# A change to a kernel

A Trainium2 kernel in raw Bass. Each change is traced through the code before it is run; then its result is given, and at the end why.

## The inputs

From the reference program:

~~~python
kernel_name = 'mk_xattn_ffn_d4_seqx_r8_a664a6'
~~~

The reference program's inputs, by name, type and shape:

~~~text
x: float32 [8, 128, 128]
ctx_1024: float32 [8, 128, 128]
mask_Bx1xSxS2_bk0: bool [8, 1, 128, 128]
L0_xattn_Wq: float32 [128, 128]
L0_xattn_Wk: float32 [128, 128]
L0_xattn_Wv: float32 [128, 128]
L0_xattn_Wo: float32 [128, 128]
L0_ffn_Ws: float32 [128, 8]
L0_ffn_bs: float32 [8]
L0_ffn_W1: float32 [8, 128, 512]
L0_ffn_b1: float32 [8, 512]
L0_ffn_W2: float32 [8, 512, 128]
L0_ffn_b2: float32 [8, 128]
L1_xattn_W_q: float32 [128, 128]
L1_xattn_W_k: float32 [128, 128]
L1_xattn_W_v: float32 [128, 128]
L1_xattn_W_proj: float32 [128, 128]
L1_xattn_b_proj: float32 [128]
L1_ffn_w_gate: float32 [384, 128]
L1_ffn_w_up: float32 [384, 128]
L1_ffn_w_down: float32 [128, 384]
L2_xattn_Wq: float32 [128, 128]
L2_xattn_bq: float32 [128]
L2_xattn_Wkv: float32 [128, 256]
L2_xattn_bkv: float32 [256]
L2_xattn_Wo: float32 [128, 128]
L2_xattn_bo: float32 [128]
L2_ffn_centroids: float32 [8, 128]
L2_ffn_ln_g: float32 [8, 128]
L2_ffn_ln_b: float32 [8, 128]
L2_ffn_W1: float32 [8, 128, 512]
L2_ffn_b1: float32 [8, 512]
L2_ffn_W2: float32 [8, 512, 128]
L2_ffn_b2: float32 [8, 128]
L3_xattn_Wq: float32 [16, 128, 8]
L3_xattn_bq: float32 [16, 8]
L3_xattn_Wk: float32 [16, 128, 8]
L3_xattn_bk: float32 [16, 8]
L3_xattn_Wv: float32 [16, 128, 8]
L3_xattn_bv: float32 [16, 8]
L3_xattn_Wo: float32 [128, 128]
L3_xattn_bo: float32 [128]
L3_ffn_routers: float32 [4, 128, 16]
L3_ffn_W1: float32 [16, 128, 512]
L3_ffn_W2: float32 [16, 512, 128]
~~~

## The kernel

This version passes the check below. Parts that the changes do not touch are left out, as marked.

~~~python
import concourse.bass as bass
from concourse import mybir
from contextlib import ExitStack
F32 = mybir.dt.float32
BF16 = mybir.dt.bfloat16
I32 = mybir.dt.int32
U32 = mybir.dt.uint32
U8 = mybir.dt.uint8
ALU = mybir.AluOpType
ACT = mybir.ActivationFunctionType
AX = mybir.AxisListType
P = 128
B = 8
D = 128
# ... lines 15 to 18 left out
F = 512
FC = F // P
QF = 384
QC = QF // P
E8, E16 = 8, 16
SB = 64
NG = 16
XG = 8
GS = E16 * SB // P
NG8 = 12
ORDER = [g for n in range(GS) for g in (n, GS + n)]
ORDER8 = [g for n in range(E8 * SB // P) for g in (n, GS + n)] + list(range(GS + E8 * SB // P, 2 * GS))
# ... lines 31 to 54 left out
        self.before, self.par = before, par
# ... lines 56 to 64 left out
def build(nc, a, out):
    ctx = ExitStack()
    with ctx:
        def sb(name, shape, dt=F32):
            return ctx.enter_context(nc.sbuf_tensor(name, shape, dt))
        sems = {}
        def S(name):
            if name not in sems:
                sems[name] = ctx.enter_context(nc.semaphore(name))
            return sems[name]
        def due(n):
            return not (isinstance(n, int) and n <= 0)
        x = sb("x", [P, B, D])
        xn = sb("xn", [P, B, D])
# ... lines 79 to 85 left out
        o_sb = sb("o_sb", [P, D])
        oT = sb("oT", [P, P])
        scr = sb("scr", [P, 3 * QC * B * P])
        PT = [scr[:, 0:2048].rearrange("p (c n) -> p c n", c=2), scr[:, 6144:8192].rearrange("p (c n) -> p c n", c=2)]
        QT = scr[:, 2048:4096].rearrange("p (c b q) -> p c b q", c=2, b=B)
        Km = scr[:, 4096:6144].rearrange("p (u c v k) -> p u c v k", u=2, c=2, v=HV)
        work = scr[0:E8, 4096:5120]
        brow = scr[0:2 * 8, 4096:4096 + P].rearrange("p (h r) -> p h r", h=HC)
        craw = scr[:, 0:B * D].rearrange("p (b d) -> p b d", b=B)
        fill = sb("fill", [P, B, P], BF16)
        mask8 = sb("mask8", [P, B, P], U8)
        wq = sb("wq", [P, 4, H, ROWS])
        wk = sb("wk", [P, 4, H, ROWS])
        wv = sb("wv", [P, 4, D])
        wo = sb("wo", [P, 4, D])
        bcol = sb("bcol", [P, 8, 2])
        bv = sb("bv", [P, 2, D])
        bo = sb("bo", [P, 3, D])
        ident = sb("ident", [P, P])
        identb = sb("identb", [P, P], BF16)
        tri = sb("tri", [P, P], BF16)
        ones = sb("ones", [P, P])
        onesb = sb("onesb", [P, P], BF16)
        hmask = sb("hmask", [P, HC])
        hmask4 = sb("hmask4", [P, HV])
        ind = sb("ind", [P, 2, 2, HC * P], BF16)
        half = sb("half", [P, B])
        spare = sb("spare", [P, 1])
        stats = sb("stats", [P, B, 6])
        mv = sb("mv", [P, B, 2])
        rstd = sb("rstd", [P, B])
        big = sb("big", [P, 4 * E8 * F])
        wraw = big[:, 2 * E8 * F:2 * E8 * F + 1280].rearrange("p (n d) -> p n d", n=10)
        wqr = big[:, 2 * E8 * F + 1280:2 * E8 * F + 2432].rearrange("p (n k) -> p n k", n=3)
        W1 = {0: big[:, 0:E8 * F], 2: big[:, 2 * E8 * F:3 * E8 * F], 3: big[:, 0:E16 * F]}
# ... lines 121 to 128 stand in the diff
        b8 = sb("b8", [E8, F])
        e8w = sb("e8w", [E8, 3, D])
        rw = sb("rw", [P, 2, E8])
        rw16 = sb("rw16", [P, NT, E16])
        bs8 = sb("bs8", [P, E8])
        lg = sb("lg", [P, B * E16])
        lt = sb("lt", [P, B * E16])
        ohb = sb("ohb", [P, B * E16], BF16)
        r1 = sb("r1", [P, B])
        wtop = sb("wtop", [P, B])
        erev = sb("erev", [P, E16])
        c1 = sb("c1", [P, E16])
        c2 = sb("c2", [P, E16])
        ci = sb("ci", [P, E16], I32)
        slotf = sb("slotf", [P, B])
        slot = sb("slot", [P, B], I32)
        jrow = sb("jrow", [1, NG])
        iot = scr[:, 8448:8448 + P].bitcast(I32)
        iotp = sb("iotp", [P, 1], I32)
        lanes = sb("lanes", [P, P], BF16)
        row = sb("row", [P, 1])
        tiles = sb("tiles", [P, B])
        rowi = sb("rowi", [P, NG], I32)
        groups = sb("groups", [P, NG], BF16)
        far = sb("far", [P, E16])
        blank = sb("blank", [P, 2, NG], BF16)
        jcmp = scr[0:1, 7040:7040 + NG * E16].rearrange("p (j e) -> p j e", j=NG)
        bef = sb("bef", [1, NG])
        be = sb("be", [1, NG], I32)
        lane = sb("lane", [P, B])
        group = sb("group", [P, B])
        tok2 = sb("tok2", [P, B, 2], BF16)
        w3 = sb("w3", [P, B, 3], BF16)
# ... lines 162 to 164 left out
        xs = sb("xs", [P, 2, D])
        xsT = sb("xsT", [P, 2, P])
        hb = sb("hb", [P, F])
        oU = hb
        hs = sb("hs", [P, F])
        hT = sb("hT", [P, F])
        ys = sb("ys", [P, 2, D])
# ... lines 172 to 181 left out
        b1z = hT[:, 0:FC * E8 * (2 * E8 - 1)].rearrange("p (c e z) -> p c e z", c=FC, e=E8)
        KTf = KT[:, :, :, :].rearrange("p c b k -> p (c b k)")
        W1d = [KTf[:, 0:2 * F], KTf[:, 2 * F:4 * F], scr[:, 7296:7296 + 2 * F]]
# ... lines 185 to 194 left out
        xn_d = nc.dram_tensor("xn_d", (B * P + P, D), F32, kind="Internal").ap()
        ya_d = nc.dram_tensor("ya_d", (B * P + NG * P, D), F32, kind="Internal").ap()
        yb_d = nc.dram_tensor("yb_d", (B * P + NG * P, D), F32, kind="Internal").ap()
# ... lines 198 to 210 left out
        bank = [psum[:, n, :] for n in range(8)]
# ... lines 212 to 226 left out
        def pool_attention(pool, L):
            n0 = B * L
            def masked_keys(i):
                for c in range(2):
                    if i >= 2:
                        pool.wait_ge(S(f"weights_ps{c}"), n0 + i - 1)
                    pool.tensor_tensor(Km[:, i % 2, c, :, :], KT[:, c, i, :].unsqueeze(1).to_broadcast([P, HV, P]),
                                       hmask4[:, :].unsqueeze(2).to_broadcast([P, HV, P]), ALU.mult
# ... lines 235 to 238 left out
        def act_xnT(act, m):
            for n in range(2):
                act.wait_ge(S("xnT_ps"), 2 * m + n + 1)
                act.activation(xnT[:, 512 * n:512 * n + 512], bank[n], ACT.Copy).then_inc(S("xnT_copied"), 1)
        def act_attention(act, L):
# ... lines 244 to 250 left out
            def exp(i, c):
# ... lines 252 to 254 left out
                act.activation(PT[i % 2][:, c, :], pair(weights_unit(i, c)), ACT.Exp, scale=SCALE
                               ).then_inc(S(f"exp{c}"), 1)
            def copy_oU(i):
# ... lines 258 to 260 left out
                act.activation(oU[:, :], bank[6], ACT.Copy).then_inc(S("oU_copied"), 1)
            def copy_oT(i):
                act.wait_ge(S("oT_ps"), n0 + i + 1)
                act.activation(oT[:, :], bank[7][:, 0:P], ACT.Copy).then_inc(S("oT_copied"), 1)
# ... lines 265 to 291 left out
        def dve_attention(dve, link, L):
# ... lines 293 to 317 left out
            def normalise(i):
                dve.wait_ge(S("avs_ps"), n0 + i + 1)
                link(dve, dve.reciprocal(rs[:, :].unsqueeze(2), avs[:, :, DH:DH + 1]))
                dve.tensor_tensor(o_sb[:, :].rearrange("p (h d) -> p h d", h=H), avs[:, :, 0:DH],
                                  rs[:, :].unsqueeze(2).to_broadcast([P, H, DH]), ALU.mult
# ... lines 323 to 369 left out
        def pe_attention(pe, L):
# ... lines 371 to 377 left out
            if L == 2:
                pe.wait_ge(S("x_quantised"), 2)
                pe.wait_ge(S("b2_folded"), 1)
# ... lines 381 to 387 left out
            def scores(i, c):
# ... lines 389 to 398 left out
                if L == 1:
                    for r in range(2):
                        ins = pe.matmul(bank[u + r].rearrange("p (j k) -> p j k", j=4), identb[:, :],
                                        fill[:, i, :].unsqueeze(1).to_broadcast([P, 4, P]),
# ... lines 403 to 419 left out
            def weights(i, c):
# ... lines 421 to 434 left out
                for r in range(2):
# ... lines 436 to 440 left out
                    if L == 1:
                        ins = pe.matmul(bank[u + r].rearrange("p (j k) -> p j k", j=4), fill[:, i, :],
                                        identb[:, :].unsqueeze(1).to_broadcast([P, 4, P]),
# ... lines 444 to 528 left out
        def pe_blocks(pe, m):
            n0 = m.before
            w1, w2 = W1[m.layer], W2[m.layer]
            def tokens(j, p):
                pe.wait_ge(S(f"gathered{p}"), m.stored(j, p) + 16)
                if due(n0 + j):
                    pe.wait_ge(S("xsT_copied"), n0 + j)
                pe.transpose(bank[0][:, 0:P], xs[:, p, :], ident[:, :]).then_inc(S("xsT_ps"), 1)
            def hidden(j, p):
                e = expert(pe, m, j)
                pe.wait_ge(S("xsT_copied"), n0 + j + 1)
                pe.matmul(bank[1], xsT[:, p, :], w1[:, bass.ds(e * F, F)], start=True, stop=True
                          ).then_inc(S("h_ps"), 1)
            def transposes(j):
# ... lines 543 to 545 left out
                for c in range(FC):
# ... lines 547 to 554 left out
            def outputs(j, p):
# ... lines 556 to 559 left out
                for c in range(FC):
                    ins = pe.matmul(bank[3][:, 0:D], hT[:, P * c:P * c + P], w2[:, bass.ds(e * F + P * c, D)],
                                    start=c == 0, stop=c == FC - 1)
# ... lines 563 to 586 left out
        def dve_blocks(dve, link, m):
# ... lines 588 to 593 left out
            def copy_xsT(j, p):
# ... lines 595 to 597 left out
                dve.tensor_copy(xsT[:, p, :], bank[0][:, 0:P]).then_inc(S("xsT_copied"), 1)
# ... lines 599 to 605 left out
            def outputs(j, p):
# ... lines 607 to 613 left out
                dve.tensor_tensor(ys[:, p, :], bank[3][:, 0:D], bias, ALU.add).then_inc(S("y_ready"), 1)
# ... lines 615 to 631 left out
        def pe_counts(pe, k, E):
            pe.wait_ge(S("onehot"), k.route + 1)
            pe.matmul(bank[5][:, 0:B * E], tri[:, :], ohb[:, 0:B * E], start=True, stop=False)
            for b in range(B - 1):
                n = B - 1 - b
                pe.matmul(bank[5][:, E * b + E:B * E].rearrange("p (b e) -> p b e", b=n), onesb[:, :],
                          ohb[:, E * b:E * b + E].unsqueeze(1).to_broadcast([P, n, E]),
# ... lines 639 to 643 left out
        def dve_softmax(dve, link, k, E, bias=None):
# ... lines 645 to 648 left out
            else:
                link(dve, dve.tensor_tensor(v(lg), v(bank[4]), bias.unsqueeze(1).to_broadcast([P, B, E]), ALU.add))
            link(dve, dve.tensor_reduce(r1[:, :].unsqueeze(2), v(lg), AX.X, ALU.max))
            dve.tensor_tensor(v(lg), v(lg), r1[:, :].unsqueeze(2).to_broadcast([P, B, E]), ALU.subtract
                              ).then_inc(S("logits_shifted"), 1)
            dve.wait_ge(S("logits_exp"), k.exps + 1)
            link(dve, dve.tensor_reduce(r1[:, :].unsqueeze(2), v(lt), AX.X, ALU.add))
            link(dve, dve.reciprocal(r1[:, :], r1[:, :]))
            return dve.tensor_tensor(v(lt), v(lt), r1[:, :].unsqueeze(2).to_broadcast([P, B, E]), ALU.mult)
# ... lines 658 to 713 left out
        def dve_quantised_weights(dve, link):
            v = wqr[:, :, :].rearrange("p n (k i) -> p (n k) i", i=32)
            wide = lambda t: t[:, :].unsqueeze(2).to_broadcast([P, 36, 32])
            flat = wqr[:, :, :].rearrange("p n k -> p (n k)")
            dve.wait_ge(S("ld_wqr"), 48)
            link(dve, dve.tensor_reduce(wsc[:, :].unsqueeze(2), v, AX.X, ALU.max, apply_absolute_value=True))
            link(dve, dve.tensor_scalar(wsc[:, :], wsc[:, :], 1.0 / WMAX, TINY, ALU.mult, ALU.max))
            link(dve, dve.reciprocal(wrc[:, :], wsc[:, :]))
            link(dve, dve.tensor_tensor(v, v, wide(wrc), ALU.mult))
            link(dve, dve.tensor_scalar(flat, flat, WMAX, -WMAX - 1.0, ALU.min, ALU.max))
            link(dve, dve.tensor_scalar(flat, flat, MAGIC, MAGIC, ALU.add, ALU.subtract))
            dve.tensor_tensor(v, v, wide(wsc), ALU.mult).then_inc(S("wq4"), 1)
        def pe_later_weights(pe):
            pe.wait_ge(S("ld_wt"), 64)
            for n in range(4):
                ins = pe.transpose(bank[2][:, P * n:P * n + P], wraw[:, 6 + n, :], ident[:, :])
            ins.then_inc(S("wt_ps"), 1)
            pe.wait_ge(S("ld_e8w"), 48)
            for n in range(3):
                ins = pe.transpose(bank[3][:, E8 * n:E8 * n + E8], e8w[:, n, :], ident[0:E8, 0:E8])
            ins.then_inc(S("e8w_ps"), 1)
            pe.wait_ge(S("wq4"), 1)
            pe.wait_ge(S("xnT_copied"), 4)
            for n in range(3):
                for t in range(QC):
                    ins = pe.transpose(bank[[0, 1, 5][n]][:, P * t:P * t + P], wqr[:, n, P * t:P * t + P], ident[:, :])
                ins.then_inc(S("wq4T_ps"), 1)
            pe.wait_ge(S("wq4T"), 3)
            pe.wait_ge(S("e8w_copied"), 1)
            pe.wait_ge(S("wt_copied"), 1)
        def act_later_weights(act):
            act.wait_ge(S("wt_ps"), 1)
            for n, dst in enumerate((wq[:, 1, :, 0:DH], wk[:, 1, :, 0:DH])):
                act.activation(dst, bank[2][:, P * n:P * n + P].rearrange("p (h d) -> p h d", h=H), ACT.Copy)
            act.activation(wv[:, 1, :], bank[2][:, 2 * P:3 * P], ACT.Copy)
# ... lines 749 to 754 stand in the diff
                act.activation(wqT[:, n, :], bank[[0, 1, 5][n]][:, 0:QF], ACT.Copy).then_inc(S("wq4T"), 1)
        def scale_of(k):
            return qs[:, k, :] if k < 3 else qo[:, k - 3, :]
        def dve_scale(dve, link, k, unit=None):
            if unit is not None:
                link(dve, dve.tensor_scalar(am[:, 4:5], unit, 1.0 / QMAX, None, ALU.mult))
            dst = scale_of(k)
            dve.wait_ge(S("max_all_ps"), k + 1)
            link(dve, dve.tensor_reduce(am[:, 5:6], bank[7][:, 0:P], AX.X, ALU.max))
            by = 1.0 / QMAX if unit is None else am[:, 4:5]
            link(dve, dve.tensor_scalar(dst[:, 0:1], am[:, 5:6], by, TINY, ALU.mult, ALU.max))
            ins = dve.reciprocal(dst[:, 1:2], dst[:, 0:1])
            if unit is not None:
                link(dve, ins)
                ins = dve.tensor_scalar(dst[:, 1:2], dst[:, 1:2], unit, None, ALU.mult)
            ins.then_inc(S("q_scale"), 1)
            dve.wait_ge(S("q_scale"), k + 1)
            return dst
        def pe_scale(pe, k):
            pe.wait_ge(S("row_max"), k + 1)
            pe.matmul(bank[7][:, 0:P], am[:, 6:7].to_broadcast([P, P]), ident[:, :], start=True, stop=True
                      ).then_inc(S("max_all_ps"), 1)
        def dve_quantised(dve, link):
            dve.memset(magic, MAGIC)
            dve.memset(unmagic, -MAGIC)
            dve.wait_ge(S("xn_ready"), 32)
            dve.tensor_reduce(am[:, 6:7], xn[:, :, :].rearrange("p b d -> p (b d)"), AX.X, ALU.max,
                              apply_absolute_value=True).then_inc(S("row_max"), 1)
            qx = dve_scale(dve, link, 0)
            h0, h1 = xnT[:, 0:512], xnT[:, 512:1024]
            dve.wait_ge(S("xnT_ps"), 7)
            link(dve, dve.tensor_scalar(h0, bank[0], qx[:, 1:2], MAGIC, ALU.mult, ALU.add))
# ... lines 787 to 802 left out
            qu = dve_scale(dve, link, 2, qx[:, 0:1])
            for c in range(QC):
                v = QV[:, c, :]
                dve.wait_ge(S("gate_scaled"), c + 1)
                link(dve, dve.tensor_scalar(v, v, MAGIC, MAGIC + 65535.0, ALU.max, ALU.min))
                link(dve, dve.scalar_tensor_tensor(v, v, MAGIC, QG[:, c, :], ALU.subtract, ALU.mult))
                last = dve.tensor_reduce(rs[:, c:c + 1], v, AX.X, ALU.max, apply_absolute_value=True)
            link(dve, last)
            dve.tensor_reduce(am[:, 6:7], rs[:, 0:QC], AX.X, ALU.max).then_inc(S("row_max"), 1)
            link(dve, dve.tensor_scalar(rs[:, 8:9], qg[:, 0:1], 2.0 ** -16, None, ALU.mult))
            qv = dve_scale(dve, link, 3, rs[:, 8:9])
            for c in range(QC):
                v = QV[:, c, :]
                if c < 2:
                    link(dve, dve.tensor_scalar(v, v, qv[:, 1:2], MAGIC, ALU.mult, ALU.add))
                else:
                    dve.wait_ge(S("act_scaled"), 2)
                dve.wait_ge(S("up_whole"), c + 1)
                ins = dve.scalar_tensor_tensor(v, v, MAGIC, QU[:, c, :], ALU.subtract, ALU.mult)
                link(dve, ins)
                last = dve.tensor_reduce(rs[:, c:c + 1], v, AX.X, ALU.max, apply_absolute_value=True)
            link(dve, last)
            dve.tensor_reduce(am[:, 6:7], rs[:, 0:QC], AX.X, ALU.max).then_inc(S("row_max"), 1)
            link(dve, dve.tensor_tensor(rs[:, 9:10], qv[:, 0:1], qu[:, 0:1], ALU.mult))
            qw = dve_scale(dve, link, 4, rs[:, 9:10])
            for c in range(2):
                v = QV[:, c, :]
                link(dve, dve.tensor_scalar(v, v, qw[:, 1:2], MAGIC, ALU.mult, ALU.add))
                dve.tensor_scalar(v, v, MAGIC, None, ALU.subtract).then_inc(S("o_whole"), 1)
            for n in range(2):
                dve.wait_ge(S("down_ps"), n + 1)
                xv = x[:, 4 * n:4 * n + 4, :].rearrange("p b d -> p (b d)")
                dve.scalar_tensor_tensor(xv, bank[n], qw[:, 0:1], xv, ALU.mult, ALU.add).then_inc(S("x_quantised"), 1)
# ... lines 836 to 849 stand in the diff
                           ).then_inc(S("act_scaled"), 1)
            act.wait_ge(S("gu_ps"), 6)
            act.wait_ge(S("q_scale"), 2)
            qg = scale_of(1)
            act.activation(QG[:, 2, :].rearrange("p (h n) -> p h n", h=2), psum[:, PAIRS[2], :], ACT.Identity,
                           scale=qg[:, 1:2], bias=magic).then_inc(S("gate2_taken"), 1)
            act.wait_ge(S("gate_taken"), 1)
            act.activation(QG[:, 0, :], QG[:, 0, :], ACT.Identity, bias=unmagic).then_inc(S("act_step"), 1)
            for c in range(QC):
                if c == 0:
                    act.wait_ge(S("act_step"), 1)
                else:
                    act.wait_ge(S("gate_whole"), c)
                act.activation(QV[:, c, :], QG[:, c, :], ACT.Sigmoid, scale=qg[:, 0:1]).then_inc(S("act_step"), 1)
                act.wait_ge(S("act_step"), c + 2)
                act.activation(QV[:, c, :], QV[:, c, :], ACT.Identity, scale=65536.0, bias=magic
                               ).then_inc(S("gate_scaled"), 1)
            act.wait_ge(S("q_scale"), 3)
# ... lines 868 to 883 stand in the diff
                pool.wait_ge(S("gate_taken" if c == 1 else "gate2_taken"), 2 if c == 1 else 1)
                pool.tensor_scalar(QG[:, c, :], QG[:, c, :], MAGIC, None, ALU.subtract).then_inc(S("gate_whole"), 1)
            for c in range(QC):
# ... lines 887 to 901 stand in the diff
                for e in experts:
                    if e == 0:
                        pe.wait_ge(S("b1_copied"), 1)
                        pe.matmul(y, ident[0:E8, 0:E8], b28[:, :], start=True, stop=False, skip_group_check=True)
                    for c in range(FC):
                        ins = pe.matmul(y, b1z[:, c, e, E8 - 1 - e:2 * E8 - 1 - e], W2[2][:, F * e + P * c:F * e + P * c + D],
                                        start=False, stop=e == E8 - 1 and c == FC - 1, skip_group_check=True)
                    if e == E8 - 1:
                        ins.then_inc(S("b2_folded_ps"), 1)
            def product(which, n):
                c, k, h = GU[n]
                pe.matmul(bank[k], wqT[:, which, P * c:P * c + P], xnT[:, 512 * h:512 * h + 512], start=True, stop=True
                          ).then_inc(S("gu_ps"), 1)
# ... lines 915 to 929 stand in the diff
                else:
                    pe.wait_ge(S("gate2_taken"), 1)
# ... lines 932 to 941 stand in the diff
                else:
                    pe.wait_ge(S("act_scaled"), 3)
                for b in range(B):
                    ins = pe.matmul(bank[b // 4][:, P * (b % 4):P * (b % 4) + P], QV[:, c, P * b:P * b + P],
                                    wqT[:, 2, P * c:P * c + P], start=c == 0 and b % 4 == 0, stop=c == QC - 1,
                                    skip_group_check=True)
                    if c == QC - 1 and b % 4 == 3:
                        ins.then_inc(S("down_ps"), 1)
        LAY = [M1] + MC
        def order(li):
            return ORDER if li >= 0 else ORDER8
        def chain_group(li, g):
            return LAY[li + 1].before + g
        def static(li, g):
            return order(li)[g] < GS
        def at(li, d):
            return order(li).index(GS + d)
        def staged(li, d):
            return GS * (li + 1) + d + 1
        def rows_in(li, g):
            n = g // XG + 1
            if li >= 0:
                n += NG // XG * li + (NG8 - g % XG + XG - 1) // XG
            return 16 * n
        def staged_experts(engine, li, d):
            _, e = nc.values_load_multi_w_load_instructions(
                be[0:1, 2 * d:2 * d + 2], engines=[engine], min_val=0, max_val=LAY[li + 1].E - 1,
                skip_runtime_bounds_check_because="a count of at most E experts, clamped to E - 1 when written")
            return e
        def sp_chain(sp, li):
            sp.wait_ge(S("rows_out"), 16 * (LAY[li + 1].before + LAY[li + 1].nb - B))
            for n in range(2):
# ... lines 974 to 976 left out
        def act_chain(act, li):
# ... lines 978 to 981 left out
            else:
                for n in range(2):
                    act.wait_ge(S("ohT_ps"), n + 1)
                    act.activation(ohT[:, 512 * n:512 * n + 512], bank[6 + n][0:E8, :], ACT.Copy).then_inc(S("ohT_copied"), 1)
                for n, dst in enumerate((hs, hT)):
                    act.wait_ge(S("bias_ps"), n + 1)
                    act.activation(dst[:, :], bank[6 + n], ACT.Copy).then_inc(S("bias_copied"), 1)
                act.wait_ge(S("ld_e2"), 16 * (1 + FC))
            if li == 0:
                act.wait_ge(S("ld_e3"), 16 * (1 + FC))
            def hidden(g):
# ... lines 993 to 996 left out
                if li < 0:
                    ins = act.activation(hsg[:, g % 2, :], bank[1 + g % 2], ACT.Copy)
                elif li:
                    if g == 0:
                        act.wait_ge(S("wslot_ready"), li)
                    ins = act.activation(hsg[:, g % 2, :], bank[1 + g % 2], ACT.Silu,
                                         scale=wslot[:, ORDER[g]:ORDER[g] + 1])
# ... lines 1004 to 1006 left out
            def outputs(g):
                act.wait_ge(S("y_ps"), chain_group(li, g) + 1)
                act.activation(ysg[:, g, :], bank[[5, 7][g % 2]][:, 0:D], ACT.Copy).then_inc(S("y_ready"), 1)
            def stage(d):
# ... lines 1011 to 1014 left out
                for u, e in enumerate(staged_experts(mybir.EngineType.Activation, li, d)):
                    ins = act.activation(W2d[d % len(W2d)][:, F * u:F * u + F], W2[k.layer][:, bass.ds(e * F, F)], ACT.Copy)
                ins.then_inc(S("w2_staged"), 1)
            ready = [max(at(li, d) - 1, at(li, d - len(W2d)) + 3 if d >= len(W2d) else 0) for d in range(GS)]
            for t in range(k.nb + 2):
# ... lines 1020 to 1023 left out
                for d in range(GS):
                    if ready[d] == t:
                        stage(d)
        def pool_chain(pool, li):
            k = LAY[li + 1]
            pool.wait_ge(S("group1_ready"), k.route + 1)
            pool.tensor_tensor(tokg[:, :, :, :], group1[:, :, :].unsqueeze(2).to_broadcast([P, B, 2, NG]),
                               tok2[:, :, :].unsqueeze(3).to_broadcast([P, B, 2, NG]), ALU.mult
                               ).then_inc(S("tokg_ready"), 1)
            if li > 0:
                pool.wait_ge(S("w3_ready"), li)
                pool.tensor_tensor(wg[:, :, :, :], group1[:, :, :].unsqueeze(3).to_broadcast([P, B, NG, 3]),
                                   w3[:, :, :].unsqueeze(2).to_broadcast([P, B, NG, 3]), ALU.mult
# ... lines 1037 to 1040 left out
            for g, q in enumerate(order(li)):
# ... lines 1042 to 1055 left out
            for g, q in enumerate(order(li)):
# ... lines 1057 to 1059 left out
        def dve_chain(dve, link, li):
# ... lines 1061 to 1063 left out
            wide = lambda t: t[:, :].unsqueeze(2).to_broadcast([P, B, E])
            over = lambda t: t[:, 0:E].unsqueeze(1).to_broadcast([P, B, E])
            def choose():
# ... lines 1067 to 1071 left out
                link(dve, dve.tensor_reduce(r1[:, :].unsqueeze(2), v(lg), AX.X, ALU.max))
# ... lines 1073 to 1075 left out
                else:
# ... lines 1077 to 1079 left out
                    dve.tensor_reduce(wrest[:, :].unsqueeze(2), v(lt), AX.X, ALU.add).then_inc(S("exp_summed"), 1)
                    link(dve, dve.scalar_tensor_tensor(v(lg), v(lg), TIE, over(erev), ALU.is_ge, ALU.mult))
                link(dve, dve.tensor_reduce(r1[:, :].unsqueeze(2), v(lg), AX.X, ALU.max))
                dve.tensor_tensor(v(ohb), v(lg), wide(r1), ALU.is_equal).then_inc(S("onehot"), 1)
            def slots():
                e1, e2 = c1[:, 0:E], c2[:, 0:E]
                dve.wait_ge(S("counts"), k.route + 1)
                link(dve, dve.tensor_scalar(e1, bank[5][:, 256:256 + E], float(SB), 1.0 / SB, ALU.max, ALU.mult))
                link(dve, dve.tensor_scalar(e1, e1, 0.5 + 0.5 / SB, MAGIC, ALU.subtract, ALU.add))
# ... lines 1089 to 1091 left out
                link(dve, dve.scalar_tensor_tensor(e1, e1, float(SB), far[:, 0:E], ALU.mult, ALU.add))
                rank = v(bank[5])
                link(dve, dve.scalar_tensor_tensor(v(lg), rank, float(SB), over(c1), ALU.is_ge, ALU.mult))
                link(dve, dve.tensor_tensor(v(lg), rank, v(lg), ALU.add))
                link(dve, dve.tensor_tensor(v(lg), v(lg), v(ohb), ALU.mult))
                link(dve, dve.tensor_reduce(slotf[:, :].unsqueeze(2), v(lg), AX.X, ALU.add))
                link(dve, dve.scalar_tensor_tensor(slotf[:, :], r1[:, :], -float(SB), slotf[:, :], ALU.mult, ALU.add))
# ... lines 1099 to 1105 left out
                dve.tensor_tensor(group1[:, :, :], groups[:, :].unsqueeze(1).to_broadcast([P, B, NG]),
                                  group[:, :].unsqueeze(2).to_broadcast([P, B, NG]), ALU.is_equal
                                  ).then_inc(S("group1_ready"), 1)
                dve.tensor_tensor(lane1[:, :, :], lanes[:, :].unsqueeze(1).to_broadcast([P, B, P]),
                                  lane[:, :].unsqueeze(2).to_broadcast([P, B, P]), ALU.is_equal
                                  ).then_inc(S("lane1_ready"), 1)
            def tokens_of_slots():
                dve.wait_ge(S("tok_ps"), k.route + 1)
                dve.tensor_scalar(rowi[:, :], bank[4][:, 256:256 + NG], float(B * P), None, ALU.min
                                  ).then_inc(S("rowi_ready"), 1)
                dve.tensor_copy(tok[:, :], bank[4][:, 256:256 + NG]).then_inc(S("tok_ready"), 1)
            def experts_of_blocks():
                n = NG
                j = jcmp[:, :, 0:E]
                link(dve, dve.tensor_tensor(j, c2[0:1, 0:E].unsqueeze(1).to_broadcast([1, n, E]),
                                            jrow[:, :].unsqueeze(2).to_broadcast([1, n, E]), ALU.is_le))
                link(dve, dve.tensor_reduce(bef[:, :].unsqueeze(2), j, AX.X, ALU.add))
                dve.tensor_scalar(be[:, :], bef[:, :], float(E - 1), None, ALU.min).then_inc(S("block_experts"), 1)
            def weights_of_slots():
                dve.wait_ge(S("wslot_ps"), li)
                dve.tensor_reduce(wslot[:, :].unsqueeze(2), bank[5][:, 384:384 + 3 * NG].rearrange("p (g n) -> p g n", n=3),
                                  AX.X, ALU.add).then_inc(S("wslot_ready"), 1)
            def next_weights():
                dve.wait_ge(S("exp_summed"), li + 1)
                link(dve, dve.reciprocal(wtop[:, :], wrest[:, :]))
                if li == NT - 1:
                    return
                link(dve, dve.tensor_copy(w3[:, :, 0], wtop[:, :]))
                link(dve, dve.tensor_tensor(wrest[:, :], wtop[:, :], w3[:, :, 0], ALU.subtract))
                link(dve, dve.tensor_copy(w3[:, :, 1], wrest[:, :]))
                link(dve, dve.tensor_tensor(wrest[:, :], wrest[:, :], w3[:, :, 1], ALU.subtract))
                dve.tensor_copy(w3[:, :, 2], wrest[:, :]).then_inc(S("w3_ready"), 1)
            def copy_xsT(g):
                n = chain_group(li, g)
# ... lines 1140 to 1154 stand in the diff
                else:
                    ins = dve.tensor_copy(hTg[:, g % 2, :], bank[[3, 6][g % 2]])
                ins.then_inc(S("hT_copied"), 1)
            def stage(d):
                if d == 0:
                    dve.wait_ge(S("block_experts"), k.route + 1)
                if d >= len(W1d):
                    dve.wait_ge(S("h_ps"), chain_group(li, at(li, d - len(W1d))) + 1)
                for u, e in enumerate(staged_experts(mybir.EngineType.DVE, li, d)):
                    if li < 0:
                        dve.tensor_copy(nbd[:, d, :, u:u + 1], nb1[:, :, bass.ds(e, 1)])
                    ins = dve.tensor_copy(W1d[d % len(W1d)][:, F * u:F * u + F], W1[k.layer][:, bass.ds(e * F, F)])
                ins.then_inc(S("w1_staged"), 1)
            choose()
            if li < 0:
                finish_layernorm(dve, 6, xn, xn2)
            slots()
            tokens_of_slots()
            experts_of_blocks()
            if li > 0:
                weights_of_slots()
            if li >= 0:
# ... lines 1177 to 1184 stand in the diff
            for t in range(k.nb + 1):
                if t > 0:
                    copy_hT(t - 1)
                if t + 1 < k.nb:
                    copy_xsT(t + 1)
                for d in range(1, GS):
                    if ready[d] == t:
                        stage(d)
            if li < 0:
                dve.wait_ge(S("x_plus"), 3)
                for n in range(2):
                    dve.wait_ge(S(f"yt_ld{n}"), 16)
                    h = slice(4 * n, 4 * n + 4)
                    last = dve.tensor_tensor(x[:, h, :], x[:, h, :], yt[:, h, :], ALU.add)
                link(dve, last)
            if li == NT - 1:
                for n in range(2):
                    dve.wait_ge(S(f"yt_ld{n}"), 16 * (NT + 1))
                    h = slice(4 * n, 4 * n + 4)
                    link(dve, dve.tensor_tensor(yt[:, h, :], yt[:, h, :],
                                                wtop[:, h].unsqueeze(2).to_broadcast([P, 4, D]), ALU.mult))
                    dve.tensor_tensor(x[:, h, :], x[:, h, :], yt[:, h, :], ALU.add).then_inc(S("x_final"), 1)
        def pe_chain(pe, li):
            k = LAY[li + 1]
            def weights(w, ring, g, u):
                q = order(li)[g]
                if q < GS:
                    return w[k.layer][:, F * (2 * q + u):F * (2 * q + u) + F]
                return ring[(q - GS) % len(ring)][:, F * u:F * u + F]
            for n in range(2):
                half_tiles = range(4 * n, 4 * n + 4)
                if li > 0:
                    pe.wait_ge(S(f"yt_ld{n}"), 16 * (li + 1))
# ... lines 1218 to 1223 left out
                pe.wait_ge(S("ld_rw16"), 16)
            pe_logits(pe, k, rw16[:, li, :] if li >= 0 else rw[:, 1, :], k.E)
            pe_counts(pe, k, k.E)
            if li < 0:
                for b in range(B):
                    ins = pe.matmul(bank[6 + b // 4][0:E8, P * (b % 4):P * (b % 4) + P], ohb[:, E8 * b:E8 * b + E8],
                                    identb[:, :], start=True, stop=True)
                    if b % 4 == 3:
                        ins.then_inc(S("ohT_ps"), 1)
                pe.wait_ge(S("b2_folded"), 1)
                for b in range(B):
                    pe.wait_ge(S("ohT_copied"), b // 4 + 1)
                    ins = pe.matmul(bank[6 + b // 4][:, P * (b % 4):P * (b % 4) + P], ohT[:, P * b:P * b + P], b2p[:, :],
                                    start=True, stop=True)
                    if b % 4 == 3:
                        ins.then_inc(S("bias_ps"), 1)
            pe.wait_ge(S("lane1_ready"), k.route + 1)
            pe.wait_ge(S("tokg_ready"), k.route + 1)
            for n in range(2):
                pe.matmul(bank[4][:, 256:256 + NG], identb[:, :], blank[:, n, :], start=n == 0, stop=False)
            for b in range(B):
                for n in range(2):
                    ins = pe.matmul(bank[4][:, 256:256 + NG], lane1[:, b, :], tokg[:, b, n, :],
                                    start=False, stop=b == B - 1 and n == 1)
            ins.then_inc(S("tok_ps"), 1)
            if li > 0:
                pe.wait_ge(S("wg_ready"), li)
                for b in range(B):
                    ins = pe.matmul(bank[5][:, 384:384 + 3 * NG], lane1[:, b, :], wg[:, b, :, :].rearrange("p g n -> p (g n)"),
                                    start=b == 0, stop=b == B - 1)
                ins.then_inc(S("wslot_ps"), 1)
            if li == 0:
# ... lines 1256 to 1262 stand in the diff
                pe.wait_ge(S("xsT_copied"), n)
                pe.transpose(bank[0][:, 0:P], xsg[:, g % XG, :], ident[:, :]).then_inc(S("xsT_ps"), 1)
            def hidden(g):
                n = chain_group(li, g)
                if not static(li, g):
                    pe.wait_ge(S("w1_staged"), staged(li, order(li)[g] - GS))
                pe.wait_ge(S("xsT_copied"), n + 1)
                if g > 1:
                    pe.wait_ge(S("h_ready"), n - 1)
                for u in range(2):
                    rows = slice(SB * u, SB * u + SB)
                    ins = pe.matmul(bank[1 + g % 2][rows, :], xsT[:, g % 2, rows],
                                    weights(W1, W1d, g, u), start=True, stop=True)
                ins.then_inc(S("h_ps"), 1)
            def transposes(g):
                n = chain_group(li, g)
                pe.wait_ge(S("h_ready"), n + 1)
                if g > 1:
                    pe.wait_ge(S("hT_copied"), n - 1)
                for c in range(FC):
                    ins = pe.transpose(bank[[3, 6][g % 2]][:, P * c:P * c + P], hsg[:, g % 2, P * c:P * c + P],
                                       ident[:, :])
                ins.then_inc(S("hT_ps"), 1)
            def outputs(g):
                n = chain_group(li, g)
                pe.wait_ge(S("hT_copied"), n + 1)
                if not static(li, g):
                    pe.wait_ge(S("w2_staged"), staged(li, order(li)[g] - GS))
                if g > 1:
                    pe.wait_ge(S("y_ready"), n - 1)
                for c in range(FC):
                    for u in range(2):
                        ins = pe.matmul(bank[[5, 7][g % 2]][SB * u:SB * u + SB, 0:D],
                                        hTg[:, g % 2, P * c + SB * u:P * c + SB * u + SB],
                                        weights(W2, W2d, g, u)[:, P * c:P * c + D],
                                        start=c == 0, stop=c == FC - 1, skip_group_check=True)
# ... lines 1299 to 1310 left out
        def load_experts(sp, L):
            k = f"L{L}_ffn_"
            sp.dma_start(W1[L].rearrange("p (e f) -> p e f", e=E8), a[k + "W1"].rearrange("e d f -> d e f")
                         ).then_inc(S(f"ld_e{L}"), 16)
            for c in range(FC):
                sp.dma_start(W2[L].rearrange("p (e c d) -> p e c d", e=E8, c=FC)[:, :, c, :],
# ... lines 1317 to 1319 left out
        def _(sp):
# ... lines 1321 to 1325 left out
            for n, ap in ((2, hc(a["L2_xattn_bq"])), (6, hc(a["L2_xattn_bkv"][0:D])),
# ... lines 1327 to 1339 left out
            sp.dma_start(bs8[:, :], row(a[k + "bs"]).to_broadcast([P, E8])).then_inc(S("ld_b0"), 16)
# ... lines 1341 to 1345 left out
            sp.dma_start(wraw[:, 3, :], a["L2_xattn_Wkv"][:, 0:D]).then_inc(S("ld_w"), 16)
            for n, k in ((4, "L3_xattn_Wq"), (5, "L3_xattn_Wk")):
                sp.dma_start(wraw[:, n, :].rearrange("p (h k) -> p h k", h=H), hdk(a[k])).then_inc(S("ld_w"), 16)
            sp.dma_start(wv[:, 2, :], a["L2_xattn_Wkv"][:, D:2 * D]).then_inc(S("ld_wv"), 16)
# ... lines 1350 to 1352 left out
            sp.dma_start(bv[:, 0, :], row(a["L2_xattn_bkv"][D:2 * D]).to_broadcast([P, D])).then_inc(S("ld_bo"), 16)
            sp.dma_start(bv[:, 1, :], a["L3_xattn_bv"].rearrange("h (a d) -> a (h d)", a=1).to_broadcast([P, D])
                         ).then_inc(S("ld_bo"), 16)
            for n, k in enumerate(["L1_xattn_b_proj", "L2_xattn_bo", "L3_xattn_bo"]):
                sp.dma_start(bo[:, n, :], row(a[k]).to_broadcast([P, D])).then_inc(S("ld_bo"), 16)
# ... lines 1358 to 1361 left out
            sp.dma_start(b1r[:, :, :].rearrange("p e f -> p (e f)"),
                         a[k + "b1"].rearrange("e (a f) -> a (e f)", a=1).to_broadcast([P, E8 * F])
                         ).then_inc(S("ld_b0"), 16)
            sp.dma_start(b2r[:, :, :].rearrange("p e d -> p (e d)"),
                         a[k + "b2"].rearrange("e (a d) -> a (e d)", a=1).to_broadcast([P, E8 * D])
# ... lines 1367 to 1369 left out
            for t in (xn_d, ya_d, yb_d):
                sp.dma_start(t[B * P:B * P + P, :], hT[:, 0:D]).then_inc(S("spare_cleared"), 16)
# ... lines 1372 to 1378 left out
            sp.dma_start(W1[3].rearrange("p (e f) -> p e f", e=E16), a["L3_ffn_W1"].rearrange("e d f -> d e f")
# ... lines 1380 to 1383 left out
            for c in range(FC):
                sp.dma_start(W2[3].rearrange("p (e c d) -> p e c d", e=E16, c=FC)[:, :, c, :],
# ... lines 1386 to 1396 left out
        def _(pool):
# ... lines 1398 to 1435 left out
            pool.tensor_scalar(groups[:, :], iot[:, 0:NG], -float(GS), None, ALU.add)
            pool.tensor_scalar(far[:, :], iot[:, 0:E16], -float(SB), float(SB * (E16 - 1)), ALU.mult, ALU.add)
            pool.tensor_copy(row[:, :], iotp[:, :])
            pool.tensor_scalar(blank[:, 0, :], iot[:, 0:NG], float(P), float(B * P), ALU.mult, ALU.add)
            pool.tensor_scalar(tiles[:, :], iot[:, 0:B], float(P), -float(P * (B + GS)), ALU.mult, ALU.add)
            pool.tensor_copy(blank[:, 1, :], iotp[:, 0:1].to_broadcast([P, NG]))
# ... lines 1442 to 1461 left out
        def _(act):
# ... lines 1463 to 1465 left out
            for n in range(2):
                act.wait_ge(S("ctx_ps"), n + 1)
                act.activation(ctxT[:, 512 * n:512 * n + 512], bank[n], ACT.Copy).then_inc(S("ctx_copied"), 1)
            act.wait_ge(S("bcol_ps"), 1)
            act.activation(bcol[:, :, :].rearrange("p n c -> p (n c)"), bank[2][:, 0:16], ACT.Copy
# ... lines 1471 to 1508 left out
        def _(pe):
# ... lines 1510 to 1523 left out
            for L in range(4):
                pe_attention(pe, L)
                if L == 0:
                    pe.wait_ge(S("ld_b0"), 64)
                    pe.wait_ge(S("ld_e0"), 16 * (1 + FC))
# ... lines 1529 to 1539 left out
_OUT = (B, P, D)
# ... lines 1541 to 1554 left out
~~~

## The check

Each version is built for the chip and then run in the instruction-level simulator with its race detector on. The run must end, and the outputs must be finite and agree with the reference within bounds. A version can fail by a data race, a semaphore race, a deadlock, NaN or inf, wrong values, a read of memory that it has not written, or a refusal by the build. The simulator fills memory that was never written with NaN and refuses most reads of bytes that still belong to an earlier tile. The race detector takes semaphore waits and drains, with what follows from them, as order. Queue order serves between TensorE's matmuls and transposes, except in the row-tile case below; on another engine it does not order a compute instruction's write after an earlier compute instruction's read, whatever the distance. It also counts as data races, when nothing orders them, two engines on one PSUM bank and 32-partition quadrant, reads included; two matmuls from different row tiles of one tiling mode into one bank and quadrant; and two Pool instructions in which different Q7 cores both read or both write the same 16 partitions, the cores being counted from each operand's start partition. A wait on an engine's compute instruction covers its earlier compute instructions. Most reads of SBUF or PSUM bytes last written under another tensor's name are refused, padding included.

## Change 1, to the kernel above

~~~diff
--- before.py
+++ after.py
@@ -121,8 +121,8 @@
         W2 = {0: big[:, E8 * F:2 * E8 * F], 2: big[:, 3 * E8 * F:4 * E8 * F], 3: big[:, E16 * F:2 * E16 * F]}
         b1r = sb("b1r", [P, E8, F])
         b2r = sb("b2r", [P, E8, D])
-        nb1 = sb("nb1", [P, FC, E8])
-        nbd = sb("nbd", [P, GS, FC, 2])
+        nb1 = sb("nb1", [P, FC + 1, E8])
+        nbd = sb("nbd", [P, GS, FC + 1, 2])
         b28 = sb("b28", [E8, D])
         b2p = sb("b2p", [E8, D])
         lnT = sb("lnT", [P, 2, E8])
@@ -749,6 +749,7 @@
             act.activation(wo[:, 1, :], bank[2][:, 3 * P:4 * P], ACT.Copy).then_inc(S("wt_copied"), 1)
             act.wait_ge(S("e8w_ps"), 1)
             act.activation(lnT[:, :, :].rearrange("p n e -> p (n e)"), bank[3][:, 0:2 * E8], ACT.Copy)
+            act.activation(nb1[:, FC, :], bank[3][:, 0:E8], ACT.Copy)
             act.activation(rw[:, 1, :], bank[3][:, 2 * E8:3 * E8], ACT.Copy).then_inc(S("e8w_copied"), 1)
             for n in range(3):
                 act.wait_ge(S("wq4T_ps"), n + 1)
@@ -836,14 +837,6 @@
             dve.wait_ge(S("x_quantised"), 2)
         def act_quantised(act):
             act.activation(spare[:, :], half[:, 0:1], ACT.Sigmoid)
-            for e in range(E8):
-                act.wait_ge(S("b1_folded_ps"), e + 1)
-                w = W1[2][:, F * e:F * e + F]
-                act.activation(w, w, ACT.Copy, scale=lnT[:, 0, e:e + 1]).then_inc(S("w1_folded"), 1)
-            b1p = bank[6][:, 0:FC * E8].rearrange("p (c e) -> p c e", c=FC)
-            act.activation(nb1[:, :, :], b1p, ACT.Copy, scale=-1.0)
-            act.wait_ge(S("b1z_clear"), 1)
-            act.activation(b1z[:, :, :, E8 - 1], b1p, ACT.Copy).then_inc(S("b1_copied"), 1)
             act.wait_ge(S("xnT_ps"), 8)
             act.wait_ge(S("q_scale"), 1)
             act.activation(xnT[:, 512:1024], bank[1], ACT.Identity, scale=scale_of(0)[:, 1:2], bias=magic
@@ -868,16 +861,21 @@
             for c in range(QC):
                 act.activation(QU[:, c, :].rearrange("p (h n) -> p h n", h=2), psum[:, PAIRS[c], :], ACT.Identity,
                                scale=scale_of(2)[:, 1:2], bias=magic).then_inc(S("up_taken"), 1)
+            b1p = bank[6][:, 0:FC * E8].rearrange("p (c e) -> p c e", c=FC)
+            act.wait_ge(S("b1_folded_ps"), 1)
+            act.activation(nb1[:, 0:FC, :], b1p, ACT.Copy, scale=-1.0)
+            act.wait_ge(S("b1z_clear"), 1)
+            act.activation(b1z[:, :, :, E8 - 1], b1p, ACT.Copy).then_inc(S("b1_copied"), 1)
             act.wait_ge(S("q_scale"), 4)
             act.activation(QV[:, 2, :], QV[:, 2, :], ACT.Identity, scale=scale_of(3)[:, 1:2], bias=magic
                            ).then_inc(S("act_scaled"), 1)
-            act.wait_ge(S("b2_folded_ps"), 1)
-            act.activation(b2p[:, :], bank[6][0:E8, P:P + D], ACT.Copy).then_inc(S("b2_folded"), 1)
             act.wait_ge(S("q_scale"), 5)
             act.activation(QV[:, 2, :], QV[:, 2, :], ACT.Identity, scale=scale_of(4)[:, 1:2], bias=magic
                            ).then_inc(S("act_step"), 1)
             act.wait_ge(S("act_step"), QC + 2)
             act.activation(QV[:, 2, :], QV[:, 2, :], ACT.Identity, bias=unmagic).then_inc(S("act_scaled"), 1)
+            act.wait_ge(S("b2_folded_ps"), 1)
+            act.activation(b2p[:, :], bank[6][0:E8, P:P + D], ACT.Copy).then_inc(S("b2_folded"), 1)
         def pool_quantised(pool):
             pool.memset(hT[:, :], 0.0).then_inc(S("b1z_clear"), 1)
             for c in range(1, QC):
@@ -887,15 +885,16 @@
                 pool.wait_ge(S("up_taken"), c + 1)
                 pool.tensor_scalar(QU[:, c, :], QU[:, c, :], MAGIC, None, ALU.subtract).then_inc(S("up_whole"), 1)
         def pe_quantised(pe):
-            def fold_b1():
+            def fold_b1(experts):
                 p = lambda c, e: bank[6][:, E8 * c + e:E8 * c + e + 1]
-                for c in range(FC):
+                for c in range(FC if experts[0] == 0 else 0):
                     pe.matmul(bank[6][:, E8 * c:E8 * c + E8], b8[:, P * c:P * c + P], ident[0:E8, 0:E8],
                               start=c == 0, stop=False, skip_group_check=True)
-                for e in range(E8):
+                for e in experts:
                     for c in range(FC):
                         ins = pe.matmul(p(c, e), W1[2][:, F * e + P * c:F * e + P * c + P], lnT[:, 1, e:e + 1],
                                         start=False, stop=True, skip_group_check=True)
+                if experts[-1] == E8 - 1:
                     ins.then_inc(S("b1_folded_ps"), 1)
             def fold_b2(experts):
                 y = bank[6][0:E8, P:P + D]
@@ -915,15 +914,16 @@
             pe.wait_ge(S("ld_e2"), 16 * (1 + FC))
             pe.wait_ge(S("ld_b2"), 32)
             pe.wait_ge(S("oU_copied"), 2 * B)
-            fold_b1()
             pe_xnT(pe, 3, "xn_ready", 3 * B)
             pe_scale(pe, 0)
+            fold_b1(range(0, 1))
             pe.wait_ge(S("wq4T"), 3)
             for n in range(6):
                 if n % 3 == 0:
                     pe.wait_ge(S("xnT_copied"), 7 + n // 3)
                 product(0, n)
             pe_scale(pe, 1)
+            fold_b1(range(1, 2))
             for c in range(QC):
                 if c < 2:
                     pe.wait_ge(S("gate_taken"), c + 1)
@@ -932,10 +932,11 @@
                 product(1, c)
                 product(1, c + 3)
             pe_scale(pe, 2)
-            fold_b2(range(0, 5))
+            fold_b1(range(2, E8))
             pe_scale(pe, 3)
-            fold_b2(range(5, E8))
+            fold_b2(range(0, 6))
             pe_scale(pe, 4)
+            fold_b2(range(6, E8))
             for c in range(QC):
                 if c < 2:
                     pe.wait_ge(S("o_whole"), c + 1)
@@ -1140,15 +1141,25 @@
                 dve.wait_ge(S("xsT_ps"), n + 1)
                 if g > 1:
                     dve.wait_ge(S("h_ps"), n - 1)
-                dve.tensor_copy(xsT[:, g % 2, :], bank[0][:, 0:P]).then_inc(S("xsT_copied"), 1)
+                if li < 0:
+                    if not static(li, g):
+                        dve.wait_ge(S("w1_staged"), staged(li, order(li)[g] - GS))
+                    two = lambda t: t.rearrange("p (u s) -> p u s", u=2)
+                    ins = dve.tensor_tensor(two(xsT[:, g % 2, :]), two(bank[0][:, 0:P]),
+                                            lane_columns(g)[:, FC, :].unsqueeze(2).to_broadcast([P, 2, SB]), ALU.mult)
+                else:
+                    ins = dve.tensor_copy(xsT[:, g % 2, :], bank[0][:, 0:P])
+                ins.then_inc(S("xsT_copied"), 1)
+            def lane_columns(g):
+                q = order(li)[g]
+                return nb1[:, :, 2 * q:2 * q + 2] if q < GS else nbd[:, q - GS, :, :]
             def copy_hT(g):
                 n = chain_group(li, g)
                 dve.wait_ge(S("hT_ps"), n + 1)
                 if g > 1:
                     dve.wait_ge(S("y_ps"), n - 1)
                 if li < 0:
-                    q = order(li)[g]
-                    b = nb1[:, :, 2 * q:2 * q + 2] if q < GS else nbd[:, q - GS, :, :]
+                    b = lane_columns(g)[:, 0:FC, :]
                     four = lambda t: t.rearrange("p (c u s) -> p c u s", c=FC, u=2)
                     ins = dve.tensor_tensor(four(hTg[:, g % 2, :]), four(bank[[3, 6][g % 2]]),
                                             b.unsqueeze(3).to_broadcast([P, FC, 2, SB]), ALU.max)
@@ -1177,8 +1188,6 @@
                 next_weights()
             if li == 0:
                 dve.wait_ge(S("ld_e3"), 16 * (1 + FC))
-            if li < 0:
-                dve.wait_ge(S("w1_folded"), E8)
             ready = [max(at(li, d) - 3, at(li, d - len(W1d)) + 1 if d >= len(W1d) else 0) for d in range(GS)]
             stage(0)
             copy_xsT(0)
@@ -1256,7 +1265,6 @@
                 pe.wait_ge(S("ld_e3"), 16 * (1 + FC))
             if li < 0:
                 pe.wait_ge(S("bias_copied"), 2)
-                pe.wait_ge(S("w1_folded"), E8)
             def tokens(g):
                 n = chain_group(li, g)
                 pe.wait_ge(S(f"rows_in{g % XG}"), rows_in(li, g))
~~~

### Trace

**Step 1. Hunks in order.**
- nb1 goes to [P, FC+1, E8] and nbd to [P, GS, FC+1, 2]: 32 and 64 more bytes per partition.
- act_later_weights adds an ACT copy of bank[3][:, 0:E8] into nb1[:, FC, :].
- act_quantised loses the W1[2] scaling (`w1_folded`). The nb1 and b1z copies from bank 6 move behind the `up_taken` activations, and the b2p copy moves to the end.
- `fold_b1` takes an experts range; `b1_folded_ps` rises once instead of eight times.
- pe_quantised spreads fold_b1 as 0, 1, 2..7, and fold_b2 as 0..5, 6..7.
- copy_xsT for li < 0 becomes a multiply by plane FC, with a DVE wait on `w1_staged`; copy_hT takes planes 0:FC.
- DVE and PE lose their waits `w1_folded >= E8`.

**Step 2. Is the arithmetic the same?** Before, W1[2] of expert e had its rows scaled by lnT[:, 0, e]. lnT is bank[3][:, 0:16] as (n e), so lnT[:, 0, e] is bank[3][:, e], exactly what lands in nb1[:, FC, e]. Row d of W1 meets row d of xsT, so scaling xsT[d, lane] by the lane's expert column gives the same product. fold_b1 read unscaled W1 before as well, since the scale waited for `b1_folded_ps`. Only rounding differs.

**Step 3. Shapes and lane mapping.** xsT[:, g % 2, :] becomes [P, 2, 64]. `lane_columns(g)[:, FC, :]` is [P, 2], then [P, 2, 64] by broadcast. Static q = 0..3 gives columns 0:2 to 6:8; the hidden matmul for `rows = slice(SB * u, ...)` uses expert 2q + u, which agrees. For q = 8 to 15, nbd[:, 0..7] holds be[2d + u] in column u, matching the ring weights. Stage copies nb1[:, :, ds(e, 1)], [P, 5, 1], into nbd[:, d, :, u:u+1], also [P, 5, 1]. The multiply has one PSUM input and one SBUF input on VectorE, with fp32 output to SBUF; the Trainium skill allows at most one PSUM tensor input, and this keeps to it.

**Step 4. Can DVE wait on its own future stage?** GS = 8 and ORDER8 = [0, 8, 1, 9, 2, 10, 3, 11, 12, 13, 14, 15], so at(d) = 1, 3, 5, 7, 8, 9, 10, 11. W1d has 3 slots. ready[d] for d = 1..7:
- d=1: max(0, 0) = 0; d=2: 2; d=3: max(4, 2) = 4; d=4: max(5, 4) = 5.
- d=5: max(6, 6) = 6; d=6: max(7, 8) = 8; d=7: max(8, 9) = 9.

copy_xsT(g) runs in trip t = g - 1, ahead of that trip's stages, so ready[d] must be at most g - 2. d=6: 8 against 8. d=7: 9 against 9. d=5: 6 against 7. d=1: 0 against 1. Group 1 (d=0) uses `stage(0)`, called before the loop. All are issued in time; d=6 and d=7 have no slack. The waited value is staged(-1, d) = d + 1, for example 7 for group 10, reached by stage(6).

**Step 5. Does a stage's own wait close a cycle?** stage(6) at t=8 waits for h_ps of group 7; xsT(7) was copied at t=6, and its ring slot came from stage(3) at t=4. stage(7) at t=9 waits for group 8: xsT(8) at t=7, stage(4) at t=5. hidden(8) needs h_ready of group 6, from ACT. Nothing needed lies later on DVE.

**Step 6. nbd read after write on DVE.** Queue order is no fence for this. The increment sits on the last W1d copy, after the nbd copies, and copy_xsT waits on it, so the read is ordered.

**Step 7. Who orders nb1 for DVE now that its copies have moved?** act_scaled rises first at the xnT half, second at QV[:, 2] after `q_scale` 4. The nb1 and b1z copies now precede the second. DVE has `dve.wait_ge(S("act_scaled"), 2)` in its c == 2 branch, long before the chain. That also covers nb1[:, FC, :], written earlier by ACT.

**Step 8. W1[2] from DMA to DVE.** PE waits `ld_e2`, runs fold_b1 and raises b1_folded_ps; ACT waits for that, then raises act_scaled; DVE waits 2. PE's own reads follow its `ld_e2` wait. Both removed waits are replaced by this chain.

**Step 9. fold_b1 ranges.** range(0, 1): four bias matmuls, the first with start=True clearing bank 6's bits, the others overwriting their clear columns, then expert 0 adds. range(1, 2): `FC if experts[0] == 0 else 0` gives no bias trips. range(2, 8): six experts; experts[-1] = 7, so the last matmul increments. ACT waits for 1, which matches.

**Step 10. Could products use bank 6 in between?** GU and PAIRS are left out. The passing version ran fold_b2 into bank 6 right after pe_scale(2), while ACT's reads of psum[:, PAIRS[c], :] waited for q_scale 3, after it; had PAIRS included bank 6, those values would be destroyed. pe_scale writes bank 7, xnT and down use banks 0 and 1. Before fold_b1, PE still waits `oU_copied` 2 * B.

**Step 11. Bank 6 readers.** ACT reads b1p twice after b1_folded_ps, with `b1_copied` on the second. fold_b2 waits `b1_copied` at e == 0. The b2p copy waits b2_folded_ps, raised at e == 7 in range(6, E8). Afterwards PE writes only banks 0 and 1, until attention L == 2 waits `b2_folded`. No same-bank overlap remains.

**Step 12. Cycle PE, ACT, DVE.** pe_scale(2) gives q_scale 3; ACT takes up, waits b1_folded_ps from fold_b1(2..7), then raises b1_copied. pe_scale(3) needs row_max 4, which needs gate_scaled 3, already issued. fold_b2(0..5) needs b1_copied only. q_scale 4 leads to act_scaled 2, row_max 5, pe_scale(4) and q_scale 5. act_step reaches 1 + 3 + 1 = 5 = QC + 2, then act_scaled 3. ACT then waits for b2_folded_ps, which PE reaches without ACT. The order is acyclic.

**Step 13. hT as b1z.** Pool clears it, ACT waits `b1z_clear`, PE reads after b1_copied. ACT's later bias write to hT follows its own b2_folded_ps wait, which covers those PE reads.

**Step 14. Weighing.** No fault was found. The riskiest new access is DVE's read of nbd plane FC for groups 10 and 11, closed by stages issued at t = 8 and 9 and by the `w1_staged` wait. The residual risk is an unseen line using `w1_folded` or nb1. The forecast is that the version passes.

Verdict before the run: it passes the check (chance of passing: 89 in 100).

### Result

The version passed the check.

## Why change 1 passed

A near version failed with a data race:

~~~text
RaceCondition: Single-core race (core 0)
READ(nbd) without proper synchronization with prior op WRITE(nbd) which is DVE instruction #609, but this READ is only synchronized with DVE instructions through #608.
Prior Instruction I-4130 : DVE TensorCopy out=[dt.float32@nbd_set+60:[[80, 128], [2, 5]]] in=[dt.float32@nb1_set:R[DVE_tmp_4133][[40, 128], [8, 5]]] 
Current Instruction I-4163 : DVE TensorTensor wait:S[h_ps]>=17 out=[dt.float32@xsT_set:[[256, 128], [1, 128]]] in=[dt.float32@psum_set:[[4096, 128], [1, 128]], dt.float32@nbd_set+68:[[80, 128], [1, 2], [0, 64]]] op=AluOpType.mult  update:S[xsT_copied]++1
~~~

From that version to this one:

~~~diff
--- before.py
+++ after.py
@@ -1143,4 +1143,6 @@
                     dve.wait_ge(S("h_ps"), n - 1)
                 if li < 0:
+                    if not static(li, g):
+                        dve.wait_ge(S("w1_staged"), staged(li, order(li)[g] - GS))
                     two = lambda t: t.rearrange("p (u s) -> p u s", u=2)
                     ins = dve.tensor_tensor(two(xsT[:, g % 2, :]), two(bank[0][:, 0:P]),
~~~

For `li < 0`, `copy_xsT` now reads plane `FC` of `nbd`, which `stage(d)` writes on the same engine. The checker's rule decides, shown by the message: DVE queue order does not order this read after the write, and a semaphore path or an explicit drain must.

Groups 1 to 9 also get a path through PE. The transpose waits for `xsT_copied` of the previous group, issued after the needed stage. Groups 10 and 11 do not: trip t = 8 issues `copy_xsT(9)` and then `stage(6)`, and trip 9 issues `copy_xsT(10)` and then `stage(7)`.

The near version lacked only `dve.wait_ge(S("w1_staged"), staged(li, order(li)[g] - GS))`. Its message fits d = 6: the write is at `nbd_set+60` (10 elements per d), the read at `nbd_set+68` (plane 4 of d = 6). The read is covered through #608, one short of the write #609; #608 is likely `copy_xsT(9)`.

The added wait asks for 7. That increment sits on the last `W1d` copy of `stage(6)`, behind both `nbd` copies. `stage(6)` is issued before `copy_xsT(10)`, so no deadlock follows.

The old read in `copy_hT` was covered through `hT_ps`, because PE's `hidden` waits for `w1_staged`. The near version on a chip: not run.

The trace in hindsight. The forecast was right. Steps 4 and 6 decided it: `stage(6)` and `stage(7)` fall at t = 8 and 9, with reads at t = 9 and 10, and the increment stands behind the `nbd` copies. The recount of `at`, `ready` and the waited value 7 agrees.

Step 12 is false in "which PE reaches without ACT": `fold_b2(range(6, E8))` follows `pe_scale(4)`, which needs `row_max` 5 and so `act_scaled` 2, and `b1_copied`, both from ACT. These come earlier on ACT, so no cycle forms.

Step 10 rested on inference about the left-out `GU` and `PAIRS`. The pass settles in the simulator the bank 6 doubt and the order of `nb1` from step 7.

To carry over. When a read of a staged buffer moves to an earlier instruction on the engine that stages it, check for each group that a semaphore path covers the staging write, above all where the stage is issued just after the last covered instruction. Check also that the stage is issued before the wait on it.
